# Latent projection folded into fused K and V weights, with the V bias moved into the output bias, in the attention half of the layer

A Trainium2 kernel in raw Bass, reviewed for correctness before it was run.

## The reference

~~~python
import numpy as np
import jax
import jax.numpy as jnp
def _softmax(x, axis=-1):
    return jax.nn.softmax(x, axis=axis)
def _gelu(x):
    return jax.nn.gelu(x, approximate=True)
def _silu(x):
    return jax.nn.silu(x)
def _sigmoid(x):
    return jax.nn.sigmoid(x)
def _layernorm(x, axis=-1, eps=1e-05):
    m = jnp.mean(x, axis=axis, keepdims=True)
    v = jnp.var(x, axis=axis, keepdims=True)
    return (x - m) / jnp.sqrt(v + eps)
def _scatter_add(tgt, idx, src, axis=0):
    return tgt.at[idx].add(src)
def _segment_sum(src, seg, n):
    return jax.ops.segment_sum(src, seg, n)
kernel_name = 'mk_seq_postln_d1_jaxref_r8_02c4b4'
def setup_inputs(seed: int=0):
    np.random.seed(seed)
    _w = jnp.asarray
    def _L0_attn_setup():
        import jax, jax.numpy as jnp
        import numpy as np
        DIM = 128
        HEADS = 16
        DIM_HEAD = DIM // HEADS
        LATENT = DIM // 4
        SCALE = DIM_HEAD ** (-0.5)
        key = jax.random.key(seed)
        ks = jax.random.split(key, 8)
        B, S = (2, 256)
        init = lambda k, shape, fan_in: jax.random.normal(k, shape, jnp.float32) * fan_in ** (-0.5)
        return {'x': jax.random.normal(ks[0], (B, S, DIM), jnp.float32), 'Wq': init(ks[1], (DIM, DIM), DIM), 'bq': jnp.zeros((DIM,), jnp.float32), 'Wl': init(ks[2], (DIM, LATENT), DIM), 'bl': jnp.zeros((LATENT,), jnp.float32), 'Wk': init(ks[3], (LATENT, DIM), LATENT), 'bk': jnp.zeros((DIM,), jnp.float32), 'Wv': init(ks[4], (LATENT, DIM), LATENT), 'bv': jnp.zeros((DIM,), jnp.float32), 'Wo': init(ks[5], (DIM, DIM), DIM), 'bo': jnp.zeros((DIM,), jnp.float32)}
    _L0_attn_in = _L0_attn_setup()
    def _L0_ffn_setup():
        import jax, jax.numpy as jnp
        import numpy as np
        B, L, H, E, FF, C = (4, 256, 128, 8, 512, 2)
        key = jax.random.key(seed)
        ks = jax.random.split(key, 6)
        s = 0.02
        return {'x': jax.random.normal(ks[0], (B, L, H), dtype=jnp.float32), 'Wg': jax.random.normal(ks[1], (H, E), dtype=jnp.float32) * s, 'W1': jax.random.normal(ks[2], (E, H, FF), dtype=jnp.float32) * s, 'b1': jnp.zeros((E, FF), dtype=jnp.float32), 'W2': jax.random.normal(ks[3], (E, FF, H), dtype=jnp.float32) * s, 'b2': jnp.zeros((E, H), dtype=jnp.float32)}
    _L0_ffn_in = _L0_ffn_setup()
    _d = {'L0_attn_x': _L0_attn_in['x'], 'L0_attn_Wq': _L0_attn_in['Wq'], 'L0_attn_bq': _L0_attn_in['bq'], 'L0_attn_Wl': _L0_attn_in['Wl'], 'L0_attn_bl': _L0_attn_in['bl'], 'L0_attn_Wk': _L0_attn_in['Wk'], 'L0_attn_bk': _L0_attn_in['bk'], 'L0_attn_Wv': _L0_attn_in['Wv'], 'L0_attn_bv': _L0_attn_in['bv'], 'L0_attn_Wo': _L0_attn_in['Wo'], 'L0_attn_bo': _L0_attn_in['bo'], 'L0_ffn_Wg': _L0_ffn_in['Wg'], 'L0_ffn_W1': _L0_ffn_in['W1'], 'L0_ffn_b1': _L0_ffn_in['b1'], 'L0_ffn_W2': _L0_ffn_in['W2'], 'L0_ffn_b2': _L0_ffn_in['b2']}
    _x0 = _d['L0_attn_x']
    _d['L0_attn_x'] = jax.random.normal(jax.random.fold_in(jax.random.key(seed), 1), (16, 256, 128), dtype=_x0.dtype)
    del _x0
    return _d
def reference(L0_attn_x, L0_attn_Wq, L0_attn_bq, L0_attn_Wl, L0_attn_bl, L0_attn_Wk, L0_attn_bk, L0_attn_Wv, L0_attn_bv, L0_attn_Wo, L0_attn_bo, L0_ffn_Wg, L0_ffn_W1, L0_ffn_b1, L0_ffn_W2, L0_ffn_b2):
    def _L0_attn_ref(x, Wq, bq, Wl, bl, Wk, bk, Wv, bv, Wo, bo):
        import jax, jax.numpy as jnp
        import numpy as np
        DIM = 128
        HEADS = 16
        DIM_HEAD = DIM // HEADS
        LATENT = DIM // 4
        SCALE = DIM_HEAD ** (-0.5)
        B, S, D = x.shape
        H, Dh = (HEADS, DIM_HEAD)
        q = (x @ Wq + bq).reshape(B, S, H, Dh)
        latent = x @ Wl + bl
        k = (latent @ Wk + bk).reshape(B, S, H, Dh)
        v = (latent @ Wv + bv).reshape(B, S, H, Dh)
        scores = jnp.einsum('bihd,bjhd->bhij', q, k) * SCALE
        attn = jax.nn.softmax(scores, axis=-1)
        out = jnp.einsum('bhij,bjhd->bihd', attn, v).reshape(B, S, D)
        out = out @ Wo + bo
        return out
    def _L0_ffn_ref(x, Wg, W1, b1, W2, b2):
        import jax, jax.numpy as jnp
        import numpy as np
        B, L, H, E, FF, C = (4, 256, 128, 8, 512, 2)
        b, l, h = x.shape
        e = Wg.shape[1]
        n = b * l
        k = min(max(int(n * C / e), 1), n)
        xt = x.reshape(n, h)
        S = jax.nn.sigmoid(xt @ Wg).T
        G, I = jax.lax.top_k(S, k)
        ex = xt[I]
        hid = jax.nn.gelu(jnp.einsum('ekh,ehf->ekf', ex, W1) + b1[:, None, :], approximate=False)
        out = (jnp.einsum('ekf,efh->ekh', hid, W2) + b2[:, None, :]) * G[..., None]
        new_x = jnp.zeros_like(xt).at[I.reshape(-1)].add(out.reshape(-1, h))
        return new_x.reshape(b, l, h)
    x = L0_attn_x
    x = _layernorm(x + _L0_attn_ref(x, L0_attn_Wq, L0_attn_bq, L0_attn_Wl, L0_attn_bl, L0_attn_Wk, L0_attn_bk, L0_attn_Wv, L0_attn_bv, L0_attn_Wo, L0_attn_bo), axis=-1)
    x = _layernorm(x + _L0_ffn_ref(x, L0_ffn_Wg, L0_ffn_W1, L0_ffn_b1, L0_ffn_W2, L0_ffn_b2), axis=-1)
    return x
_drawn_inputs = setup_inputs
def setup_inputs(seed=0):
    import zlib
    import numpy as np
    out = dict(_drawn_inputs(seed))
    spreads = {'L0_attn_bq': (0.0, 0.436),
     'L0_attn_bl': (0.0, 0.1),
     'L0_attn_bk': (0.0, 0.8),
     'L0_attn_bv': (0.0, 0.1),
     'L0_attn_bo': (0.0, 0.1),
     'L0_ffn_b1': (0.0, 0.427),
     'L0_ffn_b2': (0.0, 0.1)}
    factors = {}
    for name, (base, spread) in spreads.items():
        noise = np.random.default_rng([zlib.crc32(name.encode()), seed]).standard_normal(out[name].shape)
        drawn = base * np.exp(spread * noise) if base else spread * noise
        out[name] = jnp.asarray(drawn.astype(out[name].dtype))
    for name, factor in factors.items():
        out[name] = (out[name] * factor).astype(out[name].dtype)
    return out
~~~

## The kernel before

This version passed the check below.

Parts that the change does not touch are left out, as marked.

~~~python
from contextlib import ExitStack
import concourse.bass as bass
from concourse import mybir
P = 128
ALU = mybir.AluOpType
ACT = mybir.ActivationFunctionType
AX = mybir.AxisListType.X
F32 = mybir.dt.float32
F32R = mybir.dt.float32r
BF16 = mybir.dt.bfloat16
F16 = mybir.dt.float16
I32 = mybir.dt.int32
U32 = mybir.dt.uint32
BATCHES, SEQ, D = 16, 256, 128
HEADS, DH, LATENT = 16, 8, 32
EXPERTS, FF = 8, 512
TOKENS = BATCHES * SEQ
CAPACITY = TOKENS * 2 // EXPERTS
TILES = TOKENS // P
PAIRS = BATCHES // 2
NPART = TILES * EXPERTS
SCALE = DH ** -0.5
EPS = 1e-5
NR = NG = 4
TERMS = 3
GATED = D + EXPERTS
CHUNKS = CAPACITY // P
SEARCH_STEPS = 12
FBLK = FF // P
GROUPS = [(0, 2), (2, 6)]
HOT_TILES = [16, 4]
HOT_PARTS = [TILES // tiles for tiles in HOT_TILES]
EARLY_TURN = (1, 6)
BLOCKS = [[(0, 2)], [(2, 4), (6, 2)]]
TURN_CHUNK = 3
ID_BASE = TOKENS // 2
ALL_HEADS = BATCHES * HEADS
LEAD = 14
AFTER_PV = LEAD + HEADS + 2
PREP_AT = {"xT": -9, "latent": -7, "k": -4, "q": 0, "v": 25}
MAX_AT = 5
TAIL_AT = {"norm": 3, "oT": 6, "y": 10, "xcT": 14, "logits": 18}
STATS_AT, RAW_AT, WG_AT = 12, 2, 10
SLOTS, LOAD_X_AT = 3, 4
N_PERMS = 4 * 2
PREP_STEPS = 2 * HEADS
def schedule():
    at = {}
    for p in range(1, PAIRS):
        for job, step in PREP_AT.items():
            at.setdefault(PREP_STEPS * (p - 1) + (step if p > 1 else max(step, 0)), []).append((job, p))
    for m in range(BATCHES * NG):
# ... lines 53 to 57 left out
JOBS_AT = schedule()
PROLOGUE = [(job, 0) for job in PREP_AT]
NUMBER = {job: n for n, job in enumerate(PROLOGUE + [job for step in sorted(JOBS_AT) for job in JOBS_AT[step]])}
STEPS = max(JOBS_AT) + 1
# ... lines 62 to 69 left out
def post_ln_layer(nc, x, Wq, bq, Wl, bl, Wk, bk, Wv, bv, Wo, bo, Wg, W1, b1, W2, b2, out):
    with ExitStack() as ctx:
        def sb(name, shape, dt=F32):
            return ctx.enter_context(nc.sbuf_tensor(name, shape, dt))
        def psum(name, shape):
            return ctx.enter_context(nc.psum_tensor(name, shape, F32))
        def sem(name):
            return ctx.enter_context(nc.semaphore(name))
        q_split = nc.dram_tensor("q_split", [2, NR, 1 + TERMS, DH, NG, 2, SEQ], F32, kind="Internal").ap()
        k_split = nc.dram_tensor("k_split", [2, NR, 1 + TERMS, DH, NG, 2, SEQ], F32, kind="Internal").ap()
        x1_table = nc.dram_tensor("x1_table", [TOKENS, GATED], F32, kind="Internal").ap()
        summed = nc.dram_tensor("summed", [TOKENS, D], F32, kind="Internal").ap()
# ... lines 82 to 85 left out
        ps_up, ps_turn = banks[:, 0:4], banks[:, 4]
        ps_a = ps_job[:, 0]
        ident = sb("ident", [P, P])
        ones = sb("ones", [P, P])
        eps_col, warm = sb("eps_col", [P, 1]), sb("warm", [P, 1])
        wq_nat, wq = sb("wq_nat", [P, P]), sb("wq", [P, P])
        wk_nat, wk = sb("wk_nat", [LATENT, P]), sb("wk", [LATENT, P])
        wl, wv = sb("wl", [P, LATENT]), sb("wv", [LATENT + 1, P])
        wo, wg = sb("wo", [P, P]), sb("wg", [P, EXPERTS])
        bias_rows = sb("bias_rows", [1, 2, P])
        bo_all = sb("bo_all", [P, P])
        bias_perm = sb("bias_perm", [1, 2, P])
        bl_col = sb("bl_col", [LATENT, 1])
        bq_col, bk_col = sb("bq_col", [P, 1]), sb("bk_col", [P, 1])
        b1_rows, b1_cols = sb("b1_rows", [EXPERTS * FBLK, P]), sb("b1_cols", [P, EXPERTS * FBLK])
        b2_all = sb("b2_all", [P, EXPERTS, D])
        wgc = sb("wgc", [P, EXPERTS])
        rows = sb("rows", [P, TILES, GATED])
        xT = sb("xT", [P, 2 * SEQ])
        latT = sb("latT", [LATENT + 1, 2 * SEQ])
        kq_full = sb("kq_full", [P, 2, 2 * SEQ])
        k_full, q_full = kq_full[:, 0], kq_full[:, 1]
        k_hi, k_lo = sb("k_hi", [P, 2 * SEQ], F32R), sb("k_lo", [P, 2 * SEQ], F32R)
        q_hi, q_lo = sb("q_hi", [P, 2 * SEQ], F32R), sb("q_lo", [P, 2 * SEQ], F32R)
        v_stage = sb("v_stage", [P, 4, D])
        v_ones = sb("v_ones", [P, 2, 2, HEADS, 32])
        q_stack = sb("q_stack", [P, SLOTS, NR, NG, SEQ], F32R)
        k_stack = sb("k_stack", [P, 2, NG, 2, SEQ], F32R)
        row_max = sb("row_max", [P, NG, 2 * NR])
        shift_t = sb("shift_t", [2 * NR, NG, P], F32R)
        probs = sb("probs", [P, 8, 2 * SEQ])
        oT_raw = sb("oT_raw", [P, 2, SEQ])
# ... lines 118 to 123 left out
        xc_all = sb("xc_all", [P, TILES, D])
        var_all, rstd = sb("var_all", [P, TILES]), sb("rstd", [P, TILES])
        logits = sb("logits", [P, TILES, EXPERTS])
        late_in, experts_in = sem("late_in"), sem("experts_in")
        weights_in, consts_set, perm_done = sem("weights_in"), sem("consts_set"), sem("perm_done")
        bias_made, bias_out, warmed = sem("bias_made"), sem("bias_out"), sem("warmed")
        k_half_in = [sem(f"k_half_in{b}") for b in range(2)]
        zeros_set, blocks_out, padding_set = sem("zeros_set"), [sem(f"blocks_out{i}") for i in range(2)], sem("padding_set")
        x_in = [sem(f"x_in{p}") for p in range(PAIRS)]
        job_full, job_free = [sem(f"job_full{i}") for i in range(2)], [sem(f"job_free{i}") for i in range(2)]
        b1_out = sem("b1_out")
        rows_biased, latent_one = sem("rows_biased"), sem("latent_one")
        hi_done, k_hi_done, q_hi_done = sem("hi_done"), sem("k_hi_done"), sem("q_hi_done")
        k_cut, q_cut = sem("k_cut"), sem("q_cut")
        k_stored, q_stored = sem("k_stored"), sem("q_stored")
        q_in, k_in = [sem(f"q_in{i}") for i in range(SLOTS)], [sem(f"k_in{i}") for i in range(2)]
        shift_in = [sem(f"shift_in{i}") for i in range(NG)]
        first_full, first_free = sem("first_full"), sem("first_free")
        second_full, exp_done = sem("second_full"), sem("exp_done")
        v_ready, pv_done, o_copied = sem("v_ready"), sem("pv_done"), sem("o_copied")
        den_done, stats_done = sem("den_done"), sem("stats_done")
        indices_set, linked_step = sem("indices_set"), sem("linked_step")
        wg_summed, wg_centred = sem("wg_summed"), sem("wg_centred")
        var_made, means_made = sem("var_made"), sem("means_made")
        lg = sb("lg", [P, TILES, EXPERTS])
# ... lines 149 to 206 left out
        SCATTERED = 16 * CHUNKS
# ... lines 208 to 216 left out
        def made(engine, job):
            engine.wait_ge(job_full[NUMBER[job] % 2], NUMBER[job] // 2 + 1)
        def copied_out(engine, job):
            engine.wait_ge(job_free[NUMBER[job] % 2], NUMBER[job] // 2 + 1)
        x_tiled = x.rearrange("b (s p) d -> p (b s) d", p=P)
        summed_rows = summed.rearrange("(p t) d -> p t d", p=P)
        out_rows = out.rearrange("b s d -> (b s) d").rearrange("(p t) d -> p t d", p=P)
        N_WEIGHTS, N_LATE, N_EXPERTS, N_BLOCKS = 8, 3, 2, 3
        BY_DVE = 2
        QT = TILES // 4
        @block.sync
        def _(sp):
            sp.dma_start(rows[:, 0:4, 0:D], x_tiled[:, 0:4]).then_inc(x_in[0], 16)
            for dst, src in ((wl[:], Wl), (bl_col[:], bl.unsqueeze(1)), (wk_nat[:], Wk),
                             (wv[LATENT:LATENT + 1], bv.unsqueeze(0))):
                sp.dma_start(dst, src).then_inc(weights_in, 16)
            def write_blocks(ring):
                block_of = lambda split, first, last: split[ring, :, 0, first:last].rearrange("r d g s i -> r (d g s i)")
                sp.dma_start(block_of(q_split, 0, DH), probs[0:NR * 2 * DH, 0:2]).then_inc(blocks_out[ring], 16)
                sp.dma_start(block_of(k_split, 1, DH), probs[0:NR * 2 * (DH - 1), 0:2]).then_inc(blocks_out[ring], 16)
                sp.dma_start(block_of(k_split, 0, 1), probs[0:NR * 2, 2:4]).then_inc(blocks_out[ring], 16)
            sp.wait_ge(zeros_set, 2)
            write_blocks(0)
            sp.dma_start(rows[:, 4:8, 0:D], x_tiled[:, 4:8]).then_inc(x_in[1], 16)
            late_loads = [(bo_all[:], bo.unsqueeze(0).to_broadcast([P, D])), (wo[:], Wo), (wg[:], Wg)]
            assert len(late_loads) == N_LATE
            for dst, src in late_loads:
                sp.dma_start(dst, src).then_inc(late_in, 16)
            def load_shift(m):
                b, r = divmod(m, NR)
# ... lines 247 to 258 left out
            for dst, src in expert_loads:
                sp.dma_start(dst, src).then_inc(experts_in, 16)
            for side in range(2):
                load_w1(side, side)
# ... lines 263 to 282 left out
        def _(pool):
            g = nc.gpsimd
            g.memset(ident[:], 0.0).then_inc(hi_done, 1)
            pool.wait_ge(hi_done, 1)
            g.affine_select(out=ident[:], in_=ident[:], compare_op=ALU.not_equal, fill=1.0, base=0,
                            pattern=[[-1, P]], channel_multiplier=1).then_inc(consts_set, 1)
            g.memset(ones[:], 1.0).then_inc(consts_set, 1)
            g.memset(eps_col[:], EPS).then_inc(consts_set, 1)
            g.memset(probs[:, 0:2], 0.0).then_inc(zeros_set, 1)
# ... lines 292 to 294 left out
            for i in range(2):
                at = i * (DH + 1) + DH
                ins = g.memset(v_ones[:, :, :, i::2, at:at + 1], 1.0)
            ins.then_inc(consts_set, 1)
            def split(p):
                for job, full, hi, lo_, hi_sem, cut_sem, stored, dram, hi_terms in (
# ... lines 301 to 340 left out
            def copy_v(b):
# ... lines 342 to 345 left out
                for i in range(2):
                    at = i * (DH + 1)
                    g.tensor_copy(v_ones[:, side, :, i::2, at:at + DH], src[:, :, i::2]).then_inc(v_ready, 1)
            def add_bias(p):
                these = rows[:, 4 * p:4 * p + 4, 0:D]
                g.tensor_tensor(these, these, bo_all[:].unsqueeze(1).to_broadcast([P, 4, D]),
                                ALU.add).then_inc(rows_biased, 1)
            g.iota(part_i[:], pattern=[[0, 2]], base=0, channel_multiplier=1).then_inc(indices_set, 1)
            g.iota(col_i[:, 0], pattern=[[0, 16], [1, EXPERTS]], base=0, channel_multiplier=0).then_inc(indices_set, 1)
# ... lines 355 to 359 left out
            g.affine_select(out=upper_b[:], in_=ones_b[:], compare_op=ALU.is_gt, fill=0.0, base=0,
                            pattern=[[1, P]], channel_multiplier=-1).then_inc(indices_set, 1)
            split(0)
            pool.wait_ge(blocks_out[0], 16 * N_BLOCKS)
            for b in range(2):
                pool.wait_ge(k_stored, 16 * TERMS)
                g.dma_start(k_stack[:, 0, :, b].bitcast(F32),
                            k_split[0, :, :, :, :, b].rearrange("r t d g i -> (r t d) g i")).then_inc(k_half_in[b], 16)
                pool.wait_ge(padding_set, b + 1)
                load_q(b)
            copied_out(pool, ("v", 0))
            copy_v(0)
            pool.wait_ge(late_in, 16 * N_LATE)
            made(pool, ("xT", 0))
            add_bias(0)
            for p in range(1, PAIRS):
                made(pool, ("xT", p))
                add_bias(p)
                split(p)
                if p > 1:
                    copied_out(pool, ("v", p - 1))
                    copy_v(2 * p - 2)
                load_k(p)
                load_q(2 * p)
                copy_v(2 * p - 1)
# ... lines 385 to 388 left out
            for part in range(HOT_PARTS[0]):
                ts = slice(part * HOT_TILES[0], (part + 1) * HOT_TILES[0])
                pool.wait_ge(hot_b_made, part + 1)
                ids = token_id[:, ts].unsqueeze(2).unsqueeze(3).to_broadcast([P, HOT_TILES[0], GROUPS[0][1], 32])
                g.tensor_tensor(hot_b[0][:, ts], hot_b[0][:, ts], ids, ALU.mult).then_inc(hot_id_made[0], 1)
            every, halves = range(CHUNKS), (range(CHUNKS // 2), range(CHUNKS // 2, CHUNKS))
            def gather(e, chunks=every):
# ... lines 396 to 403 left out
            def scatter(e, chunks=every):
                if e:
                    pool.wait_ge(scattered[e - 1], SCATTERED)
                for c in chunks:
                    pool.wait_ge(y_made, CHUNKS * e + c + 1)
                    g.indirect_dma_start(summed, bass.IndirectOffsetOnAxis(ap=index[:, e, c:c + 1], axis=0),
                                         y_out[:, e % 2, c], None, compute_op=ALU.add).then_inc(scattered[e], 16)
            pool.wait_ge(found, 1)
            pool.wait_ge(table_out, 16)
# ... lines 413 to 421 left out
            for e in range(4, EXPERTS):
                gather(e)
                scatter(e - 2)
            scatter(EXPERTS - 2)
            scatter(EXPERTS - 1)
        @block.scalar
        def _(act):
            s = nc.scalar
            for dst, src in ((wq_nat[:], Wq), (bias_rows[:, 0], bq.unsqueeze(0)), (bias_rows[:, 1], bk.unsqueeze(0)),
                             (wv[0:LATENT], Wv)):
                act.dma_start(dst, src).then_inc(weights_in, 16)
            def evacuate(job, n):
                if job not in ("xT", "latent", "k", "q", "v", "oT", "xcT"):
                    return
                made(act, (job, n))
                bank = bank_of((job, n))
                if job == "xT":
                    ins = s.copy(xT[:], bank)
                elif job == "latent":
                    ins = s.activation(latT[0:LATENT], bank[0:LATENT], ACT.Identity, bias=bl_col[:, 0:1])
                elif job in ("k", "q"):
                    full, col, cut_sem = (k_full, bk_col, k_cut) if job == "k" else (q_full, bq_col, q_cut)
                    if n:
                        act.wait_ge(cut_sem, n)
                    ins = s.activation(full, bank, ACT.Identity, bias=col[:, 0:1])
                elif job == "v":
                    if n:
                        act.wait_ge(v_ready, 4 * n)
                    ins = s.copy(v_stage[:].rearrange("p a b -> p (a b)"), bank)
                elif job == "oT":
                    ins = s.copy(oT[:], bank[:, 0:SEQ])
                else:
                    ins = s.copy(xcT[:], bank[:, 0:SEQ])
                ins.then_inc(job_free[NUMBER[(job, n)] % 2], 1)
            act.wait_ge(consts_set, 3)
            s.activation(warm[:], eps_col[:, 0:1], ACT.Exp).then_inc(warmed, 1)
            evacuate("xT", 0)
            act.wait_ge(weights_in, 16 * N_WEIGHTS)
            act.wait_ge(bias_out, 1)
            for job, n in PROLOGUE[1:]:
                evacuate(job, n)
            for step in range(STEPS):
                p, k = divmod(step - LOAD_X_AT, PREP_STEPS)
                if k == 0 and 2 <= p + 2 < PAIRS:
                    act.dma_start(rows[:, 4 * p + 8:4 * p + 12, 0:D], x_tiled[:, 4 * p + 8:4 * p + 12]).then_inc(x_in[p + 2], 16)
                for job, n in JOBS_AT.get(step, []):
                    evacuate(job, n)
                head = step - LEAD
                b, k = divmod(head - RAW_AT - 2, HEADS)
                if k == 0 and 1 <= b <= BATCHES:
                    act.wait_ge(pv_done, NG * b)
                    if b >= 2:
                        made(act, ("norm", b - 2))
# ... lines 475 to 478 left out
                m, r = divmod(head, NR)
                act.wait_ge(second_full, head + 1)
                if r == 0 and m >= 2:
                    act.wait_ge(pv_done, m - 1)
                s.activation(probs[:, NR * (m % 2) + r], ps_second[:, head % 2], ACT.Exp, scale=SCALE).then_inc(exp_done, 1)
            act.wait_ge(var_made, 1)
            s.activation(rstd[:], var_all[:], ACT.Sqrt, bias=eps_col[:, 0:1], scale=1.0 / D).then_inc(var_rooted, 1)
            act.wait_ge(means_made, 1)
            for t in range(TILES):
                s.activation(rows[:, t, 0:D], xc_all[:, t], ACT.Identity, scale=rstd[:, t:t + 1],
                             bias=neg_mean[:, t:t + 1]).then_inc(rows_scaled, 1)
            act.wait_ge(lg_made, 1)
            s.activation(rows[:, :, D:GATED], lg[:], ACT.Sigmoid).then_inc(gates_made, 1)
            for part in range(HOT_PARTS[1]):
                act.wait_ge(hot_b_made, HOT_PARTS[0] + part + 1)
                for t in range(part * HOT_TILES[1], (part + 1) * HOT_TILES[1]):
                    flat = hot_b[1][:, t].rearrange("p e s -> p (e s)")
                    ins = s.activation(flat, flat, ACT.Copy, scale=token_id[:, t:t + 1])
                ins.then_inc(hot_id_made[1], 1)
            act.wait_ge(b1_out, 1)
            for blk in range(2 * EXPERTS):
                for f in range(FBLK):
                    act.wait_ge(up_full, FBLK * blk + f + 1)
                    if f == 0 and blk >= 2:
                        act.wait_ge(down_full, blk - 1)
                    col = FBLK * (blk // 2) + f
                    s.activation(hT[:, blk % 2, f], ps_up[:, f], ACT.Gelu, bias=b1_cols[:, col:col + 1]).then_inc(gelu_done, 1)
            def normalise(q):
                act.wait_ge(f_biased, q + 1)
                for t in range(QT * q, QT * (q + 1) - BY_DVE):
                    s.activation(xc_all[:, t], xc_all[:, t], ACT.Identity, scale=f_rstd[:, t:t + 1],
                                 bias=f_bias[:, t:t + 1]).then_inc(f_done, 1)
            for q in range(4):
                act.wait_ge(f_averaged, QT * (q + 1))
                s.activation(f_sd[:, q * QT:(q + 1) * QT].unsqueeze(2), f_mv[:, q * QT:(q + 1) * QT, 1:2], ACT.Sqrt,
                             bias=eps_col[:, 0:1]).then_inc(f_rooted, 1)
                if q:
                    normalise(q - 1)
            normalise(3)
        @block.tensor
        def _(pe):
            t_ = nc.tensor
            pe.wait_ge(consts_set, 2)
            def run_job(job, n):
                last_free(pe, (job, n))
                bank = bank_of((job, n))
                if job == "xT":
                    pe.wait_ge(x_in[n], 16)
                    for c in range(4):
                        mm = t_.transpose(bank[:, c * P:(c + 1) * P], rows[:, 4 * n + c, 0:D], ident[:])
                elif job == "latent":
                    copied_out(pe, ("xT", n))
                    mm = t_.matmul(bank[0:LATENT, :], wl[:], xT[:], start=True, stop=True)
                elif job == "k":
                    copied_out(pe, ("latent", n))
                    mm = t_.matmul(bank, wk[:], latT[0:LATENT], start=True, stop=True)
                elif job == "q":
                    mm = t_.matmul(bank, wq[:], xT[:], start=True, stop=True)
                elif job == "v":
                    for c in range(4):
                        o = bank[:, c * D:(c + 1) * D]
                        mm = t_.matmul(o, latT[:, c * P:(c + 1) * P], wv[:], start=True, stop=True)
                elif job == "max":
                    pe.wait_ge(first_free, NR * (n + 1))
                    mm = t_.transpose(bank[0:2 * NR, 0:P], row_max[:, n % NG], ident[:])
                elif job == "norm":
                    pe.wait_ge(o_copied, n + 1)
                    for i in range(2):
                        for slot_ in range(2):
                            mm = t_.transpose(bank[:, (2 * i + slot_) * P:(2 * i + slot_ + 1) * P],
                                              oT_raw[:, slot_, i * P:(i + 1) * P], ident[:])
                elif job == "oT":
                    copied_out(pe, ("norm", n))
                    for i in range(2):
# ... lines 553 to 600 left out
                    pe.wait_ge(v_ready, 2 * (b + 1))
                    if b:
                        pe.wait_ge(o_copied, b)
                for j in range(2):
                    for gg in range(NG):
                        mm = t_.matmul(ps_pv[32 * gg:32 * gg + 32, r // 2], v_ones[:, b % 2, j, head_of(r, gg)],
                                       probs[:, NG * (m % 2) + gg, j * SEQ:(j + 1) * SEQ],
                                       start=(j == 0 and r % 2 == 0), stop=(j == 1 and r % 2 == 1),
                                       tile_position=(0, 32 * gg), skip_group_check=True)
                mm.then_inc(pv_done, 1)
            run_job("xT", 0)
            pe.wait_ge(weights_in, 16 * N_WEIGHTS)
            pe.wait_ge(perm_done, N_PERMS)
            pe.wait_ge(latent_one, 1)
            for i in range(2):
                mm = t_.matmul(ps_pv[:, 0, i:i + 1], bias_perm[:, i], ones[0:1, 0:1], start=True, stop=True)
            mm.then_inc(bias_made, 1)
            for job, n in PROLOGUE[1:]:
                run_job(job, n)
            pe.wait_ge(bias_out, 1)
            for step in range(STEPS):
                for job, n in JOBS_AT.get(step, []):
                    run_job(job, n)
                if step == WG_AT:
                    pe.wait_ge(late_in, 16 * N_LATE)
                    t_.matmul(ps_pv[:, 0, 0:EXPERTS], ones[:], wg[:], start=True, stop=True).then_inc(wg_summed, 1)
                if step < ALL_HEADS:
                    first_pass(step)
                head = step - LEAD
                if 0 <= head < ALL_HEADS:
                    second_pass(head)
                m, r = divmod(head - 2, NR)
# ... lines 633 to 638 left out
            t_.transpose(ps_second[:, 0, 0:EXPERTS * FBLK], b1_rows[:],
                         ident[0:EXPERTS * FBLK, 0:EXPERTS * FBLK]).then_inc(tensor_step, 1)
            pe.wait_ge(lg_made, 1)
            for i in range(2):
# ... lines 643 to 645 left out
            pe.wait_ge(vector_step, stepped.next())
            t_.transpose(ps_pv[0:1, 0, 0:P], abs_col[:], ident[:]).then_inc(tensor_step, 1)
            pe.wait_ge(vector_step, stepped.next())
            t_.matmul(ps_a[:, 0:1], ones[0:1, :], bound[:], start=True, stop=True).then_inc(tensor_step, 1)
            for n in range(SEARCH_STEPS):
                pe.wait_ge(counted, 3 * n + 3)
                t_.matmul(ps_pv[:, 0, 0:3], same_eb[:], counts[:], start=True, stop=True).then_inc(totalled, 1)
            pe.wait_ge(vector_step, stepped.next())
            t_.matmul(ps_a[:, 0:2 * EXPERTS], ones[:], lo_hi[:].rearrange("p a e -> p (a e)"), start=True,
                      stop=True).then_inc(tensor_step, 1)
            pe.wait_ge(vector_step, stepped.next())
            t_.matmul(ps_pv[:, 0, 0:EXPERTS], ones_b[:], gt_sum[:], start=True, stop=True).then_inc(tensor_step, 1)
            def prefix(mask, which):
                flat = mask[:].rearrange("p t e -> p (t e)")
# ... lines 660 to 668 left out
                t_.matmul(ps_a[:, P:2 * P], second, before_b[:], start=False, stop=True,
                          skip_group_check=True).then_inc(tensor_step, 1)
            pe.wait_ge(vector_step, stepped.next())
            prefix(tie, 0)
# ... lines 673 to 707 left out
            def up(blk, fs):
# ... lines 709 to 713 left out
                for f in fs:
                    if blk:
                        pe.wait_ge(gelu_done, FBLK * blk + f - 3)
                    t_.matmul(ps_up[:, f], w1_buf[:, e % 2, f * P:(f + 1) * P], taken_t[blk % 2], start=True,
                              stop=True).then_inc(up_full, 1)
            def down(blk):
                e, hb = divmod(blk, 2)
# ... lines 721 to 731 left out
                mm.then_inc(down_full, 1)
            pe.wait_ge(found, 2)
            up(0, (0, 1))
            for blk in range(1, 2 * EXPERTS):
                up(blk - 1, (2, 3))
                up(blk, (0, 1))
                down(blk - 1)
            up(2 * EXPERTS - 1, (2, 3))
            down(2 * EXPERTS - 1)
        @block.vector
        def _(dve):
            v = nc.vector
            v.memset(latT[LATENT:LATENT + 1], 1.0).then_inc(latent_one, 1)
            v.memset(q_stack[:, 0].bitcast(F32), 0.0).then_inc(padding_set, 1)
            dve.wait_ge(weights_in, 16 * N_WEIGHTS)
            for nat, perm in ((wq_nat[:], wq[:]), (wk_nat[:], wk[:]), (bias_rows[:, 0], bias_perm[:, 0]),
                              (bias_rows[:, 1], bias_perm[:, 1])):
                for slot_ in range(2):
                    half = slice(slot_ * D // 2, (slot_ + 1) * D // 2)
                    v.tensor_copy(perm[:, half].rearrange("p (h d g) -> p h d g", h=2, d=DH),
                                  nat[:, half].rearrange("p (g h d) -> p h d g", g=NG, h=2)).then_inc(perm_done, 1)
            dve.wait_ge(bias_made, 1)
            v.tensor_copy(bq_col[:], ps_pv[:, 0, 0:1])
            v.tensor_copy(bk_col[:], ps_pv[:, 0, 1:2]).then_inc(bias_out, 1)
            def take_maxima(u):
                m, r = divmod(u, NR)
                dve.wait_ge(first_full, u + 1)
                if r == 0 and m >= NG:
                    made(dve, ("max", m - NG))
                v.tensor_reduce(row_max[:, m % NG, 2 * r:2 * r + 2], ps_first[:, u % 3].rearrange("p (i j) -> p i j", i=2),
                                AX, ALU.max).then_inc(first_free, 1)
            def evacuate(job, n):
                if job not in ("max", "norm", "y", "logits"):
                    return
                made(dve, (job, n))
                bank = bank_of((job, n))
                if job == "max":
# ... lines 769 to 771 left out
                elif job == "norm":
                    raw = bank.rearrange("p (x c) -> p x c", c=32)[:, :, 0:2 * (DH + 1)].rearrange("p x (h c) -> p x h c", h=2)
                    dens = den[:].rearrange("p (x h) -> p x h", h=2)
                    v.reciprocal(dens.unsqueeze(3), raw[:, :, :, DH:DH + 1]).then_inc(den_done, 1)
                    dve.wait_ge(den_done, n + 1)
                    if n:
# ... lines 778 to 784 left out
                else:
                    ins = v.tensor_copy(logits[:, 2 * n:2 * n + 2], bank[:, 0:2 * EXPERTS].rearrange("p (i e) -> p i e", i=2))
                ins.then_inc(job_free[NUMBER[(job, n)] % 2], 1)
            def take_stats(b):
                copied_out(dve, ("y", b))
# ... lines 790 to 797 left out
            v.tensor_copy(token_id[:], token_i[:])
            v.tensor_scalar(part_i[:, 0:1], part_i[:, 0:1], EXPERTS - 1, None, ALU.bitwise_and).then_inc(linked_step, 1)
            dve.wait_ge(linked_step, linked.next())
            v.tensor_scalar(part_i[:, 1:2], part_i[:, 1:2], 3, None, ALU.arith_shift_right).then_inc(linked_step, 1)
            dve.wait_ge(linked_step, linked.next())
            v.tensor_copy(part_f[:], part_i[:]).then_inc(linked_step, 1)
            dve.wait_ge(linked_step, linked.next())
            v.tensor_scalar(same_e[:], col_i[:, 0], part_f[:, 0:1], None, ALU.is_equal).then_inc(linked_step, 1)
            dve.wait_ge(linked_step, linked.next())
            v.tensor_copy(same_eb[:], same_e[:]).then_inc(linked_step, 1)
            dve.wait_ge(linked_step, linked.next())
            v.scalar_tensor_tensor(out=before_b[:], in0=col_i[:, 1], scalar=part_f[:, 1:2], in1=same_e[:],
                                   op0=ALU.is_gt, op1=ALU.mult).then_inc(linked_step, 1)
            dve.wait_ge(linked_step, linked.next())
            for slot_ in range(1, SLOTS):
                v.memset(q_stack[:, slot_].bitcast(F32), 0.0).then_inc(padding_set, 1)
            for step in range(STEPS):
                for job, n in JOBS_AT.get(step, []):
                    evacuate(job, n)
                if step == WG_AT:
                    dve.wait_ge(wg_summed, 1)
                    v.scalar_tensor_tensor(out=wgc[:], in0=ps_pv[:, 0, 0:EXPERTS], scalar=-1.0 / D, in1=wg[:],
                                           op0=ALU.mult, op1=ALU.add).then_inc(wg_centred, 1)
                if step < ALL_HEADS:
                    take_maxima(step)
# ... lines 823 to 827 left out
            v.tensor_tensor(gap[:].unsqueeze(2), stats[:, :, 1:2], stats[:, :, 4:5], ALU.subtract)
            v.tensor_tensor(var_all[:].unsqueeze(2), stats[:, :, 2:3], stats[:, :, 5:6], ALU.add).then_inc(linked_step, 1)
            dve.wait_ge(linked_step, linked.next())
            v.scalar_tensor_tensor(out=square[:], in0=gap[:], scalar=D / 4, in1=gap[:], op0=ALU.mult,
                                   op1=ALU.mult).then_inc(linked_step, 1)
            dve.wait_ge(linked_step, linked.next())
            v.tensor_tensor(var_all[:], var_all[:], square[:], ALU.add).then_inc(var_made, 1)
            v.tensor_tensor(mean2[:].unsqueeze(2), stats[:, :, 1:2], stats[:, :, 4:5], ALU.add).then_inc(linked_step, 1)
            dve.wait_ge(linked_step, linked.next())
            dve.wait_ge(var_rooted, 1)
            v.reciprocal(rstd[:], rstd[:]).then_inc(rstd_made, 1)
            dve.wait_ge(rstd_made, 1)
            v.scalar_tensor_tensor(out=neg_mean[:], in0=mean2[:], scalar=-0.5, in1=rstd[:], op0=ALU.mult,
                                   op1=ALU.mult).then_inc(means_made, 1)
            v.tensor_tensor(lg[:], logits[:], rstd[:].unsqueeze(2).to_broadcast([P, TILES, EXPERTS]),
                            ALU.mult).then_inc(lg_made, 1)
            dve.wait_ge(lg_made, 1)
            dve.wait_ge(tensor_step, read.next())
            v.tensor_copy(b1_cols[:], ps_second[:, 0, 0:EXPERTS * FBLK]).then_inc(b1_out, 1)
            dve.wait_ge(tensor_step, read.next())
            v.tensor_copy(lgT[:], ps_a[:, 0:2 * P]).then_inc(linked_step, 1)
            dve.wait_ge(linked_step, linked.next())
            v.tensor_reduce(abs_col[:], lgT[:], AX, ALU.max, apply_absolute_value=True).then_inc(vector_step, 1)
            dve.wait_ge(vector_step, sent.next())
            dve.wait_ge(tensor_step, read.next())
            v.tensor_reduce(abs_row[:], ps_pv[0:1, 0, 0:P], AX, ALU.max).then_inc(linked_step, 1)
            dve.wait_ge(linked_step, linked.next())
            v.tensor_scalar(bound[:].bitcast(I32), abs_row[:].bitcast(I32), 0x7F800000, None,
                            ALU.bitwise_and).then_inc(linked_step, 1)
            dve.wait_ge(linked_step, linked.next())
            v.tensor_scalar(bound[:], bound[:], 2.0, 2.0 ** -100, ALU.mult, ALU.max).then_inc(vector_step, 1)
            dve.wait_ge(vector_step, sent.next())
            dve.wait_ge(tensor_step, read.next())
            v.tensor_copy(bound_col[:], ps_a[:, 0:1]).then_inc(linked_step, 1)
            dve.wait_ge(linked_step, linked.next())
            v.tensor_scalar(widths[:], quarters[:], bound_col[:, 0:1], None, ALU.mult).then_inc(linked_step, 1)
            dve.wait_ge(linked_step, linked.next())
            v.tensor_scalar(thr[:], widths[:, 0], bound_col[:, 0:1], None, ALU.subtract).then_inc(linked_step, 1)
            dve.wait_ge(linked_step, linked.next())
            for n in range(SEARCH_STEPS):
# ... lines 868 to 875 left out
                v.scalar_tensor_tensor(out=thr[:], in0=widths[:, n, 1:2].to_broadcast([P, 4]), scalar=n_above[:, 0:1],
                                       in1=next_thr[:], op0=ALU.mult, op1=ALU.add).then_inc(linked_step, 1)
                dve.wait_ge(linked_step, linked.next())
            v.scalar_tensor_tensor(out=hi_col[:], in0=widths[:, SEARCH_STEPS, 1:2], scalar=4.0, in1=thr[:, 0:1],
                                   op0=ALU.mult, op1=ALU.add).then_inc(linked_step, 1)
            dve.wait_ge(linked_step, linked.next())
            v.tensor_scalar(lo_hi[:, 0], ident[:, 0:EXPERTS], thr[:, 0:1], None, ALU.mult).then_inc(linked_step, 1)
            dve.wait_ge(linked_step, linked.next())
            v.tensor_scalar(lo_hi[:, 1], ident[:, 0:EXPERTS], hi_col[:, 0:1], None, ALU.mult).then_inc(vector_step, 1)
# ... lines 885 to 1010 left out
_INS = ['L0_attn_x', 'L0_attn_Wq', 'L0_attn_bq', 'L0_attn_Wl', 'L0_attn_bl', 'L0_attn_Wk', 'L0_attn_bk',
        'L0_attn_Wv', 'L0_attn_bv', 'L0_attn_Wo', 'L0_attn_bo', 'L0_ffn_Wg', 'L0_ffn_W1', 'L0_ffn_b1',
        'L0_ffn_W2', 'L0_ffn_b2']
def kernel(**inputs):
# ... lines 1015 to 1020 left out
    for name in _INS:
        a = _np.ascontiguousarray(inputs[name])
        arrays[f"in_{name}"] = a
        args.append(nc.dram_tensor(f"in_{name}", a.shape, _mybir.dt.from_np(a.dtype), kind="ExternalInput").ap())
    out = nc.dram_tensor("out", (BATCHES, SEQ, D), F32, kind="ExternalOutput").ap()
# ... lines 1026 to 1028 left out
~~~

## The change

The change removes the per-pair latent matmul and its PSUM evacuation by multiplying Wl into Wk and Wv once in the prologue, so K and V come straight from xT. The latent bias is folded into the K bias column. The V bias is carried through Wo and added to `bo_all`, which holds because each softmax row sums to one. The preparation jobs are moved so that xT stays live until the V job has read it.

~~~diff
--- before.py
+++ after.py
@@ -36,9 +36,9 @@
 ID_BASE = TOKENS // 2
 ALL_HEADS = BATCHES * HEADS
 LEAD = 14
 AFTER_PV = LEAD + HEADS + 2
-PREP_AT = {"xT": -9, "latent": -7, "k": -4, "q": 0, "v": 25}
+PREP_AT = {"xT": -6, "k": -4, "q": -1, "v": 25}
 MAX_AT = 5
 TAIL_AT = {"norm": 3, "oT": 6, "y": 10, "xcT": 14, "logits": 18}
 STATS_AT, RAW_AT, WG_AT = 12, 2, 10
 SLOTS, LOAD_X_AT = 3, 4
@@ -94,16 +94,18 @@
         wo, wg = sb("wo", [P, P]), sb("wg", [P, EXPERTS])
         bias_rows = sb("bias_rows", [1, 2, P])
         bo_all = sb("bo_all", [P, P])
         bias_perm = sb("bias_perm", [1, 2, P])
-        bl_col = sb("bl_col", [LATENT, 1])
+        bl_col = sb("bl_col", [LATENT + 1, 1])
         bq_col, bk_col = sb("bq_col", [P, 1]), sb("bk_col", [P, 1])
         b1_rows, b1_cols = sb("b1_rows", [EXPERTS * FBLK, P]), sb("b1_cols", [P, EXPERTS * FBLK])
         b2_all = sb("b2_all", [P, EXPERTS, D])
         wgc = sb("wgc", [P, EXPERTS])
         rows = sb("rows", [P, TILES, GATED])
         xT = sb("xT", [P, 2 * SEQ])
-        latT = sb("latT", [LATENT + 1, 2 * SEQ])
+        wlT, fused = sb("wlT", [LATENT, P]), sb("fused", [P, 2, P])
+        wk_x, wv_x = fused[:, 0], fused[:, 1]
+        bv_col, wo_bv = sb("bv_col", [P, 1]), sb("wo_bv", [P, P])
         kq_full = sb("kq_full", [P, 2, 2 * SEQ])
         k_full, q_full = kq_full[:, 0], kq_full[:, 1]
         k_hi, k_lo = sb("k_hi", [P, 2 * SEQ], F32R), sb("k_lo", [P, 2 * SEQ], F32R)
         q_hi, q_lo = sb("q_hi", [P, 2 * SEQ], F32R), sb("q_lo", [P, 2 * SEQ], F32R)
@@ -132,8 +134,10 @@
         x_in = [sem(f"x_in{p}") for p in range(PAIRS)]
         job_full, job_free = [sem(f"job_full{i}") for i in range(2)], [sem(f"job_free{i}") for i in range(2)]
         b1_out = sem("b1_out")
         rows_biased, latent_one = sem("rows_biased"), sem("latent_one")
+        wl_turned, wl_copied, fused_made, fused_copied = sem("wl_turned"), sem("wl_copied"), sem("fused_made"), sem("fused_copied")
+        wo_scaled, bo_summed, bo_ready = sem("wo_scaled"), sem("bo_summed"), sem("bo_ready")
         hi_done, k_hi_done, q_hi_done = sem("hi_done"), sem("k_hi_done"), sem("q_hi_done")
         k_cut, q_cut = sem("k_cut"), sem("q_cut")
         k_stored, q_stored = sem("k_stored"), sem("q_stored")
         q_in, k_in = [sem(f"q_in{i}") for i in range(SLOTS)], [sem(f"k_in{i}") for i in range(2)]
@@ -226,9 +230,9 @@
         QT = TILES // 4
         @block.sync
         def _(sp):
             sp.dma_start(rows[:, 0:4, 0:D], x_tiled[:, 0:4]).then_inc(x_in[0], 16)
-            for dst, src in ((wl[:], Wl), (bl_col[:], bl.unsqueeze(1)), (wk_nat[:], Wk),
+            for dst, src in ((wl[:], Wl), (bl_col[0:LATENT], bl.unsqueeze(1)), (wk_nat[:], Wk),
                              (wv[LATENT:LATENT + 1], bv.unsqueeze(0))):
                 sp.dma_start(dst, src).then_inc(weights_in, 16)
             def write_blocks(ring):
                 block_of = lambda split, first, last: split[ring, :, 0, first:last].rearrange("r d g s i -> r (d g s i)")
@@ -368,9 +372,9 @@
                 pool.wait_ge(padding_set, b + 1)
                 load_q(b)
             copied_out(pool, ("v", 0))
             copy_v(0)
-            pool.wait_ge(late_in, 16 * N_LATE)
+            pool.wait_ge(bo_ready, 1)
             made(pool, ("xT", 0))
             add_bias(0)
             for p in range(1, PAIRS):
                 made(pool, ("xT", p))
@@ -430,16 +434,14 @@
             for dst, src in ((wq_nat[:], Wq), (bias_rows[:, 0], bq.unsqueeze(0)), (bias_rows[:, 1], bk.unsqueeze(0)),
                              (wv[0:LATENT], Wv)):
                 act.dma_start(dst, src).then_inc(weights_in, 16)
             def evacuate(job, n):
-                if job not in ("xT", "latent", "k", "q", "v", "oT", "xcT"):
+                if job not in ("xT", "k", "q", "v", "oT", "xcT"):
                     return
                 made(act, (job, n))
                 bank = bank_of((job, n))
                 if job == "xT":
                     ins = s.copy(xT[:], bank)
-                elif job == "latent":
-                    ins = s.activation(latT[0:LATENT], bank[0:LATENT], ACT.Identity, bias=bl_col[:, 0:1])
                 elif job in ("k", "q"):
                     full, col, cut_sem = (k_full, bk_col, k_cut) if job == "k" else (q_full, bq_col, q_cut)
                     if n:
                         act.wait_ge(cut_sem, n)
@@ -456,9 +458,9 @@
             act.wait_ge(consts_set, 3)
             s.activation(warm[:], eps_col[:, 0:1], ACT.Exp).then_inc(warmed, 1)
             evacuate("xT", 0)
             act.wait_ge(weights_in, 16 * N_WEIGHTS)
-            act.wait_ge(bias_out, 1)
+            act.wait_ge(bias_out, 2)
             for job, n in PROLOGUE[1:]:
                 evacuate(job, n)
             for step in range(STEPS):
                 p, k = divmod(step - LOAD_X_AT, PREP_STEPS)
@@ -525,20 +527,17 @@
                 if job == "xT":
                     pe.wait_ge(x_in[n], 16)
                     for c in range(4):
                         mm = t_.transpose(bank[:, c * P:(c + 1) * P], rows[:, 4 * n + c, 0:D], ident[:])
-                elif job == "latent":
+                elif job == "k":
                     copied_out(pe, ("xT", n))
-                    mm = t_.matmul(bank[0:LATENT, :], wl[:], xT[:], start=True, stop=True)
-                elif job == "k":
-                    copied_out(pe, ("latent", n))
-                    mm = t_.matmul(bank, wk[:], latT[0:LATENT], start=True, stop=True)
+                    mm = t_.matmul(bank, wk_x, xT[:], start=True, stop=True)
                 elif job == "q":
                     mm = t_.matmul(bank, wq[:], xT[:], start=True, stop=True)
                 elif job == "v":
                     for c in range(4):
                         o = bank[:, c * D:(c + 1) * D]
-                        mm = t_.matmul(o, latT[:, c * P:(c + 1) * P], wv[:], start=True, stop=True)
+                        mm = t_.matmul(o, xT[:, c * P:(c + 1) * P], wv_x, start=True, stop=True)
                 elif job == "max":
                     pe.wait_ge(first_free, NR * (n + 1))
                     mm = t_.transpose(bank[0:2 * NR, 0:P], row_max[:, n % NG], ident[:])
                 elif job == "norm":
@@ -609,16 +608,24 @@
                                        tile_position=(0, 32 * gg), skip_group_check=True)
                 mm.then_inc(pv_done, 1)
             run_job("xT", 0)
             pe.wait_ge(weights_in, 16 * N_WEIGHTS)
+            t_.transpose(ps_second[0:LATENT, 1, 0:P], wl[:], ident[:]).then_inc(wl_turned, 1)
             pe.wait_ge(perm_done, N_PERMS)
             pe.wait_ge(latent_one, 1)
-            for i in range(2):
-                mm = t_.matmul(ps_pv[:, 0, i:i + 1], bias_perm[:, i], ones[0:1, 0:1], start=True, stop=True)
-            mm.then_inc(bias_made, 1)
+            t_.matmul(ps_pv[:, 0, 0:1], bias_perm[:, 0], ones[0:1, 0:1], start=True, stop=True)
+            t_.matmul(ps_pv[:, 0, 1:2], bias_perm[:, 1], ones[0:1, 0:1], start=True, stop=False)
+            t_.matmul(ps_pv[:, 0, 1:2], wk[:], bl_col[0:LATENT], start=False, stop=True)
+            t_.matmul(ps_pv[:, 0, 2:3], wv[:], bl_col[:], start=True, stop=True).then_inc(bias_made, 1)
+            pe.wait_ge(wl_copied, 1)
+            t_.matmul(ps_second[:, 0, 0:P], wlT[:], wk[:], start=True, stop=True)
+            t_.matmul(ps_second[:, 0, P:2 * P], wlT[:], wv[0:LATENT], start=True, stop=True).then_inc(fused_made, 1)
+            pe.wait_ge(fused_copied, 1)
             for job, n in PROLOGUE[1:]:
                 run_job(job, n)
-            pe.wait_ge(bias_out, 1)
+            pe.wait_ge(bias_out, 2)
+            pe.wait_ge(wo_scaled, 1)
+            t_.matmul(ps_pv[:, 1, 0:D], ones[:], wo_bv[:], start=True, stop=True).then_inc(bo_summed, 1)
             for step in range(STEPS):
                 for job, n in JOBS_AT.get(step, []):
                     run_job(job, n)
                 if step == WG_AT:
@@ -740,20 +747,30 @@
             down(2 * EXPERTS - 1)
         @block.vector
         def _(dve):
             v = nc.vector
-            v.memset(latT[LATENT:LATENT + 1], 1.0).then_inc(latent_one, 1)
+            v.memset(bl_col[LATENT:LATENT + 1], 1.0).then_inc(latent_one, 1)
             v.memset(q_stack[:, 0].bitcast(F32), 0.0).then_inc(padding_set, 1)
             dve.wait_ge(weights_in, 16 * N_WEIGHTS)
             for nat, perm in ((wq_nat[:], wq[:]), (wk_nat[:], wk[:]), (bias_rows[:, 0], bias_perm[:, 0]),
                               (bias_rows[:, 1], bias_perm[:, 1])):
                 for slot_ in range(2):
                     half = slice(slot_ * D // 2, (slot_ + 1) * D // 2)
                     v.tensor_copy(perm[:, half].rearrange("p (h d g) -> p h d g", h=2, d=DH),
                                   nat[:, half].rearrange("p (g h d) -> p h d g", g=NG, h=2)).then_inc(perm_done, 1)
+            dve.wait_ge(wl_turned, 1)
+            v.tensor_copy(wlT[:], ps_second[0:LATENT, 1, 0:P]).then_inc(wl_copied, 1)
             dve.wait_ge(bias_made, 1)
             v.tensor_copy(bq_col[:], ps_pv[:, 0, 0:1])
             v.tensor_copy(bk_col[:], ps_pv[:, 0, 1:2]).then_inc(bias_out, 1)
+            v.tensor_copy(bv_col[:], ps_pv[:, 0, 2:3]).then_inc(bias_out, 1)
+            dve.wait_ge(fused_made, 1)
+            v.tensor_copy(fused[:].rearrange("p a b -> p (a b)"), ps_second[:, 0, 0:2 * P]).then_inc(fused_copied, 1)
+            dve.wait_ge(bias_out, 2)
+            dve.wait_ge(late_in, 16 * N_LATE)
+            v.tensor_scalar(wo_bv[:], wo[:], bv_col[:, 0:1], None, ALU.mult).then_inc(wo_scaled, 1)
+            dve.wait_ge(bo_summed, 1)
+            v.tensor_tensor(bo_all[:], bo_all[:], ps_pv[:, 1, 0:D], ALU.add).then_inc(bo_ready, 1)
             def take_maxima(u):
                 m, r = divmod(u, NR)
                 dve.wait_ge(first_full, u + 1)
                 if r == 0 and m >= NG:
~~~

## The check

The check is the build for the chip, then a run in the instruction-level simulator with its race detector on. The run must end, and the outputs must be finite and agree with the reference within bounds. The ways it can end:

A. it passes
B. a data race: two accesses to the same memory (SBUF, PSUM or DRAM) that nothing orders, a PSUM bank conflict among them
C. a semaphore race: a wait that different increments can meet, or an increment or clear that is not ordered with a wait and can change what the wait sees
D. deadlock or hang: instructions wait on each other for ever, whether the build finds the cycle, the simulator stops, or the run times out
E. NaN or inf turns up in an output or on the way
F. wrong values: finite, but they differ from the reference by more than the check allows
G. a read of memory that was never written or still holds another tile's data, or an access out of bounds
H. the build refuses the kernel: no space, an operand or instruction that the hardware rules do not allow, or a check of the builder such as low-precision accumulation
I. the chip stops the program with an error

## The review, before the run

**Lifetime of `xT` (most exposed).** V used to read `latT`; it now reads `xT`. For p ≥ 1, V(p) runs at step 32(p-1)+25. For p ≥ 2, xT(p) runs at 32(p-1)-6, so xT(p+1) runs at 32(p-1)+26, one step after V(p). ACT overwrites `xT` only after `made(act, ("xT", p+1))`, an increment that PE issues after V(p)'s matmuls in program order. With the old -9 the overwrite would have come at +23, before the read. For pair 0, V is the last prologue job and xT(1) is at step 0. For pair 1, `max(step, 0)` puts xT, k, q at step 0 in that order. K waits `copied_out(pe, ("xT", n))`, and q and v follow it on PE. Safe.

**Job banks.** `NUMBER` is rebuilt from the shorter list, so bank parity changes for every user alike. At step 26 mod 32, xT now coincides with a `y` job; PE, ACT and DVE all walk the same `JOBS_AT` order. ACT's V evacuation waits `v_ready` 4n. That needs Pool copies gated by PV work from earlier steps, so no cycle forms.

**Prologue PSUM.**
- `ps_second[0:LATENT, 1]` is written by PE, copied after `wl_turned`, and not written again until the second pass.
- `ps_second[:, 0, 0:2P]` is written by PE after `wl_copied` and read after `fused_made`. PE waits `fused_copied`.
- In `ps_pv`, column 1 is opened with start=True and its accumulating matmul follows at once. Column 2's start clears only bits afterwards (the Trainium skill's PSUM page: bits, not data), so columns 0 and 1 keep their values.
- PE waits `bias_out` 2 before writing `ps_pv[:, 1, 0:D]`, so the three column copies are finished.

**`ps_pv` reuse at `WG_AT`.** The DVE add that reads `ps_pv[:, 1, 0:D]` has no direct return semaphore to PE. PE next writes that bank at step 10. By then `first_pass`, which reuses three banks, has needed `first_free` from `take_maxima` calls that follow the add in DVE order. The max job at about step 5 also waits `first_free` 4. Ordered.

**Counts.**
- `bias_out`: two increments; ACT, PE and DVE all wait for 2.
- `weights_in`: still 4 + 4 loads, waited at 16 * 8.
- `late_in`: 3 loads, waited at 48.
- `perm_done`: 8 increments, waited at 8 before `wk` is used.
- `wl_turned`, `wl_copied`, `fused_made`, `fused_copied`, `wo_scaled`, `bo_summed`, `bo_ready`: one increment and one wait value each.

**Deadlock.** DVE now stalls on `bo_summed` until PE ends its prologue. Beyond the loads and Pool's opening constants, PE's prologue needs only ACT evacuations, which for n = 0 need nothing further from Pool, plus DVE steps that come earlier in DVE order. `late_in` comes from SP, gated only by Pool's early memsets. Pool's wait on `padding_set` 2 comes later on DVE, but nothing before that point on DVE needs it. No cycle.

**Pool.** Replacing `late_in` with `bo_ready` still covers the `bo_all` DMA, because DVE waited `late_in` before adding in place.

**Shapes and initialisation.** `bl_col` has 33 rows: 32 from DMA and row 32 from the memset, guarded by `latent_one`. `wv` has 33 rows, so `bv_col` = Wv^T bl + bv. `wlT` is [32, 128], giving Wl·Wk and Wl·Wv as [128, 128]. `wk` is already permuted, matching `bias_perm` and the K bias. `wv` and `wo` are in natural order, so scaling wo's rows by `bv_col` and summing with `ones` gives bv·Wo on every partition. The add has only one PSUM operand.

**Space.** 2048 bytes of `latT` go; 512 + 1024 + 512 + 4 arrive. This is nearly even, but the total is not visible. Seven semaphores are added.

**Numerics.** All new products are fp32. Reassociation moves K and V by about 1e-7 relative. The expert top-k can amplify this: with logits of spread about 0.23 over 4096 tokens, neighbours near the cut are about 1.7e-4 apart. An error near 1e-6 across 8 experts gives a few per cent chance of a flipped token.

**Least trusted place.** The implicit ordering around `ps_pv` and the sensitivity of the top-k cut.

Chances: A 87%, B 3%, C 1%, D 2%, E 0.5%, F 4%, G 1%, H 1%, I 0.5%.
Forecast: A

## The result

The version passed the check. It also gave the right result on a Trainium2 chip.

## An earlier try

An earlier version of this change failed with a data race:

~~~text
PsumBankConflict: PSUM bank conflict (core 0): PE WRITE(banks) and the earlier DVE READ(banks) both use PSUM bank 7, partitions 0-31, and nothing orders them: the earlier instruction is DVE instruction #11 and engine PE is only synchronized with DVE instructions through #10. Two engines may not access one 2048-byte PSUM bank within the same 32-partition quadrant at the same time, reads included and whether or not their bytes overlap (here partitions 0-31 on DVE and 0-127 on PE): the bank is one single-ported RAM per partition and the hardware does not arbitrate. On trn2 the NEFF runs to completion and NRT reports TRAINIUM_NC_ERROR_TYPE_PSUM_COLLISION (NRT_EXEC_COMPLETED_WITH_ERR, code 1004), a colliding read can return corrupted data and a colliding Activation or DVE write is mostly dropped; measured for every pairing of a PE write, an Activation read or write and a DVE read or write in one block, clean across quadrants and across banks. Order the two with a semaphore wait, or put them on different banks. (neuron-cc's scheduler fences such pairs, in a pass concourse does not run; Tile serializes the accesses to each PSUM bank.)
[cut]
~~~

From that version to this one:

~~~diff
--- before.py
+++ after.py
@@ -603,19 +603,19 @@
                 for j in range(2):
                     for gg in range(NG):
                         mm = t_.matmul(ps_pv[32 * gg:32 * gg + 32, r // 2], v_ones[:, b % 2, j, head_of(r, gg)],
                                        probs[:, NG * (m % 2) + gg, j * SEQ:(j + 1) * SEQ],
                                        start=(j == 0 and r % 2 == 0), stop=(j == 1 and r % 2 == 1),
                                        tile_position=(0, 32 * gg), skip_group_check=True)
                 mm.then_inc(pv_done, 1)
             run_job("xT", 0)
             pe.wait_ge(weights_in, 16 * N_WEIGHTS)
-            t_.transpose(ps_pv[0:LATENT, 1, 0:P], wl[:], ident[:]).then_inc(wl_turned, 1)
+            t_.transpose(ps_second[0:LATENT, 1, 0:P], wl[:], ident[:]).then_inc(wl_turned, 1)
             pe.wait_ge(perm_done, N_PERMS)
             pe.wait_ge(latent_one, 1)
             t_.matmul(ps_pv[:, 0, 0:1], bias_perm[:, 0], ones[0:1, 0:1], start=True, stop=True)
             t_.matmul(ps_pv[:, 0, 1:2], bias_perm[:, 1], ones[0:1, 0:1], start=True, stop=False)
             t_.matmul(ps_pv[:, 0, 1:2], wk[:], bl_col[0:LATENT], start=False, stop=True)
             t_.matmul(ps_pv[:, 0, 2:3], wv[:], bl_col[:], start=True, stop=True).then_inc(bias_made, 1)
             pe.wait_ge(wl_copied, 1)
             t_.matmul(ps_second[:, 0, 0:P], wlT[:], wk[:], start=True, stop=True)
             t_.matmul(ps_second[:, 0, P:2 * P], wlT[:], wv[0:LATENT], start=True, stop=True).then_inc(fused_made, 1)
@@ -752,19 +752,19 @@
             v.memset(q_stack[:, 0].bitcast(F32), 0.0).then_inc(padding_set, 1)
             dve.wait_ge(weights_in, 16 * N_WEIGHTS)
             for nat, perm in ((wq_nat[:], wq[:]), (wk_nat[:], wk[:]), (bias_rows[:, 0], bias_perm[:, 0]),
                               (bias_rows[:, 1], bias_perm[:, 1])):
                 for slot_ in range(2):
                     half = slice(slot_ * D // 2, (slot_ + 1) * D // 2)
                     v.tensor_copy(perm[:, half].rearrange("p (h d g) -> p h d g", h=2, d=DH),
                                   nat[:, half].rearrange("p (g h d) -> p h d g", g=NG, h=2)).then_inc(perm_done, 1)
             dve.wait_ge(wl_turned, 1)
-            v.tensor_copy(wlT[:], ps_pv[0:LATENT, 1, 0:P]).then_inc(wl_copied, 1)
+            v.tensor_copy(wlT[:], ps_second[0:LATENT, 1, 0:P]).then_inc(wl_copied, 1)
             dve.wait_ge(bias_made, 1)
             v.tensor_copy(bq_col[:], ps_pv[:, 0, 0:1])
             v.tensor_copy(bk_col[:], ps_pv[:, 0, 1:2]).then_inc(bias_out, 1)
             v.tensor_copy(bv_col[:], ps_pv[:, 0, 2:3]).then_inc(bias_out, 1)
             dve.wait_ge(fused_made, 1)
             v.tensor_copy(fused[:].rearrange("p a b -> p (a b)"), ps_second[:, 0, 0:2 * P]).then_inc(fused_copied, 1)
             dve.wait_ge(bias_out, 2)
             dve.wait_ge(late_in, 16 * N_LATE)
             v.tensor_scalar(wo_bv[:], wo[:], bv_col[:, 0:1], None, ALU.mult).then_inc(wo_scaled, 1)
~~~

## Why

**The `ps_pv` bank, decided by the earlier try.** That try put the transpose of `wl` in `ps_pv[0:LATENT, 1, 0:P]`.
- PE then went on to `t_.matmul(ps_pv[:, 0, 0:1], bias_perm[:, 0], ...)`. Between the two it waited only for `perm_done` and `latent_one`.
- The DVE copy into `wlT` could still be reading. Counting DVE instructions from one without waits gives two memsets and eight permuting copies, so the `wlT` copy is the eleventh. That matches "DVE instruction #11" and PE being ordered only "through #10", since `perm_done` at 8 covers the tenth.
- The columns differ, but the halves share a bank. A PV matmul fills `ps_pv[..., r // 2]` with `SEQ` = 256 fp32 values, 1024 bytes. Two such halves make 2048 bytes, one bank, and the message names bank 7 for both accesses.

**Why moving the transpose cures it.** In this version the transpose goes to `ps_second[0:LATENT, 1, 0:P]`. Each `ps_second[:, head % 2]` feeds a 512-value `probs` row, so it is a full bank. The bias matmuls in `ps_pv` now share no bank with the `wlT` copy. PE's next write to `ps_second` follows `pe.wait_ge(wl_copied, 1)` and lands in the other bank.

**Later uses of `ps_pv`.** The three bias columns are copied out before `pe.wait_ge(bias_out, 2)`, and only then does PE write `ps_pv[:, 1, 0:D]`. That order matters because it is the same bank. `pe.wait_ge(wo_scaled, 1)` gives it as well, since DVE waits `bias_out` 2 before it scales `wo`. The DVE add reads after `bo_summed`. PE's following `ps_pv` write, at `WG_AT`, is ordered indirectly: `take_maxima` comes after the add on DVE, and PE waits for `first_free`. The waits inside `first_pass` are in lines left out. The race detector's pass shows that some order exists.

**Accumulation.** Column 1 of `ps_pv[:, 0]` opens with `start=True, stop=False`, and `start=False` follows directly. If the `start=True` matmul of column 2 stood between them, it would clear the written bits of the whole bank. The `wk`·`bl_col` term would then overwrite the K bias (not run).

**Lifetime of `xT`.** For p ≥ 1, V(p) reads `xT` at 32(p-1)+25, and xT(p+1) is transposed at 32(p-1)+26. ACT overwrites `xT` only after `made(act, (job, n))`, which PE signals after V(p) in its program order. The old offset of -9 would put the overwrite at +23. ACT's write and V's read would then be unordered, or V would use the next pair's x (not run).

**DVE's own chain.** `bv_col` is read as a pointer scalar, and `dve.wait_ge(bias_out, 2)` orders that read after the copy that makes it, which program order on one engine does not guarantee. The Trainium skill's VectorE page reports such a scalar read stale by the very next instruction when there is no wait. It also reports that one instruction in between removed the fault, and here the copy into `fused` stands between, so what would happen without the wait is not shown.

**Algebra.** K becomes x·(Wl·Wk) plus `wk`ᵀ·bl plus the permuted bk. The V bias passes softmax unchanged because the weights sum to one, so it reaches the output as `bv_col`·Wo in `bo_all`. Pool's wait moved from `late_in` to `bo_ready`. Even with the old wait, Pool's read of `bo_all` would follow DVE's in-place add, through Pool's earlier wait for `padding_set` 2, since the memset that raises it to 2 comes after the add on DVE (not run).

**Not settled.** The evidence does not show how close the expert top-k comes to a flipped token under other inputs, nor how much SBUF is left.

## On a chip

This version also gave the right result on a Trainium2 chip, so the run's result itself answers for that execution. By the Trainium skill's PSUM page a collision depends on overlap in time, so the absence of bank conflicts rests on the race detector's ordering more than on one clean chip run. Nothing shown covers other inputs near the top-k cut.

## The review in hindsight

The forecast was right. The deciding steps were the `xT` lifetime worked out as +25 against +26, and the walk through the prologue's PSUM writes, where the DVE reads of `ps_second[:, 0]` and of the three `ps_pv` columns were paired with the PE waits that follow them.

The review also treated both halves of `ps_pv` as one bank when it wrote "PE next writes that bank at step 10", although the earlier read was of index 1 and the later write is to index 0. That is correct, and it is the fact on which the earlier try failed.

One real gap is that the review never derived this bank size. It listed `ps_second[:, 0]` and `ps_second[0:LATENT, 1]` in the same way as the `ps_pv` slices, without saying that the first pair are separate banks, and it used the shared bank of the `ps_pv` halves without showing why they share it. The 256-column PV output and the 512-column `probs` row show the difference.

## What to carry to other kernels

When scratch results are placed in a PSUM tensor borrowed from a later phase, compute the bytes and the bank of each index before trusting disjoint columns: here two halves of 1024 bytes are one bank, and one engine's read of one half must be ordered against another engine's write of the other. When one job is removed and a later job reads its input instead, recompute the last read of that input against its next overwrite, with real step numbers. Let no other group's `start=True` matmul in the same bank and 32-partition quadrant come between the two matmuls of an accumulation.
